# A change to a kernel

A Trainium2 kernel in raw Bass. Each change is traced through the code before it is run; then its result is given, and at the end why.

## The inputs

From the reference program:

~~~python
kernel_name = 'mk_vit_tower_d2_tok_img256_r4_c4d653'
~~~

The reference program's inputs, by name, type and shape:

~~~text
x: float32 [128, 1, 64, 64]
L0_tok_W: float32 [7, 64]
L0_tok_b: float32 [64]
L0_attn_Wk: float32 [64, 64]
L0_attn_bk: float32 [64]
L0_attn_Wq: float32 [64, 64]
L0_attn_bq: float32 [64]
L0_attn_Wv: float32 [64, 64]
L0_attn_bv: float32 [64]
L0_attn_Wr: float32 [64, 64]
L0_attn_br: float32 [64]
L0_ffn_gate_w: float32 [64, 16]
L0_ffn_gate_b: float32 [16]
L0_ffn_w1: float32 [16, 64, 128]
L0_ffn_w2: float32 [16, 64, 128]
L0_ffn_w3: float32 [16, 128, 64]
L1_attn_wqv_w: float32 [1536, 64]
L1_attn_wqv_b: float32 [1536]
L1_attn_wk: float32 [8, 64]
L1_attn_fanin_w: float32 [64, 64]
L1_attn_fanin_b: float32 [64]
L1_ffn_route_id: int32 [64]
L1_ffn_Wi: float32 [128, 64]
L1_ffn_bi: float32 [128]
L1_ffn_Wr: float32 [2, 16, 128, 128]
L1_ffn_br: float32 [2, 16, 128]
L1_ffn_Ws: float32 [2, 1, 128, 128]
L1_ffn_bs: float32 [2, 1, 128]
L1_ffn_Wo: float32 [64, 128]
L1_ffn_bo: float32 [64]
~~~

## The kernel

This version passes the check below. Parts that the changes do not touch are left out, as marked.

~~~python
from contextlib import ExitStack
import numpy as np
import concourse.bass as bass
from concourse import mybir
F32 = mybir.dt.float32
F16 = mybir.dt.float16
I32 = mybir.dt.int32
ALU = mybir.AluOpType
ACT = mybir.ActivationFunctionType
AX = mybir.AxisListType
P = 128
IMGS = 128
S = 64
D = 64
PAIRS = IMGS // 2
HEADS = 8
EXPERTS = 16
HID = 128
EPS = 1e-5
G4 = PAIRS // 4
G8 = PAIRS // 8
ORDER = "DADDADDADDADDADD"
ND, NA = ORDER.count("D"), ORDER.count("A")
W_SCALE = 64.0
LO_SCALE = 2048.0
KA = 96
QK = HEADS * D
# ... lines 28 to 34 left out
    scale = n / to
# ... lines 36 to 38 left out
def wavelet_operators():
    l1, h1 = haar_rows(64)
    l2, h2 = haar_rows(32)
    return np.stack([resize_rows(16) @ l2 @ l1, resize_rows(16) @ h2 @ l1, resize_rows(32) @ l1, resize_rows(32) @ h1])
MAPS = [(0, 0), (1, 0), (0, 1), (1, 1), (3, 2), (2, 3), (3, 3)]
def constants():
# ... lines 45 to 56 left out
                pick[1, 8 * x + g, g, x, y] = 1.0 / LO_SCALE
                pick[2, y, g, x, y] = -1.0
                pick[3, y, g, x, y] = -1.0 / LO_SCALE
    same_head = np.kron(np.eye(16), np.ones((8, 8)))
    rank = np.broadcast_to(EXPERTS - np.arange(EXPERTS), (P, EXPERTS))
    return {
        "c_rows": rows.reshape(P, 64).astype(np.float32),
        "c_cols": cols.reshape(7, 2 * 8 * P).astype(np.float32),
        "c_pick": pick.reshape(P, 8 * P).astype(np.float16),
        "c_head": same_head.astype(np.float32),
        "c_ident": np.eye(P, dtype=np.float32),
        "c_rank": np.ascontiguousarray(rank).astype(np.float32),
    }
def build(nc, a, out, scratch):
    with ExitStack() as ctx:
        def sb(name, shape, dt=F32):
            return ctx.enter_context(nc.sbuf_tensor(name, shape, dt))
        def sem(name):
            return ctx.enter_context(nc.semaphore(name))
        h = sb("h", [P, PAIRS, D])
        xn = sb("xn", [P, PAIRS + 4, D])
        big = sb("big", [P, PAIRS * D])
        big2 = sb("big2", [P, 2 * EXPERTS * (HID + 1)])
        ident = sb("ident", [P, P])
# ... lines 81 to 95 left out
        absd0 = sb("absd0", [P, NA * 1024])
# ... lines 97 to 106 left out
        w12_hi, w12_lo = (absd1[:, 2048 * n:2048 * n + 2048].bitcast(F16).rearrange("p (w e n) -> p w e n", w=2, e=EXPERTS)
                          for n in range(2))
        w3 = absd1[:, 4096:5120].rearrange("p (e o) -> p e o", e=EXPERTS)
        gate = sb("gate", [KA, EXPERTS])
        rank = sb("rank", [P, EXPERTS])
        xs4 = sb("xs4", [P, 4 * D])
        xT4 = sb("xT4", [KA, 512])
        x2 = sb("x2", [P, 2, 512], F16)
        logit = sb("logit", [P, 4, EXPERTS])
        gsc = sb("gsc", [P, 3, 4, EXPERTS])
        gst = sb("gst", [P, 7, 4])
        disp = sb("disp", [P, 2, 4, EXPERTS])
        silu = sb("silu", [P, 2, 512])
        hid = sb("hid", [P, 2, 512])
        yw = sb("yw", [P, 2, 2, 4 * D])
        acc = sb("acc", [P, 4 * D])
        wqv = sb("wqv", [KA, 3 * QK])
        fan = sb("fan", [KA, D])
        wk_diag = sb("wk_diag", [KA, HEADS, D])
# ... lines 126 to 153 left out
        pp = ctx.enter_context(nc.psum_tensor("pp", [P, 8, 512], F32))
        ps = [pp[:, i, :] for i in range(8)]
# ... lines 156 to 175 left out
        B = {n: sem("b_" + n) for n in (
# ... lines 177 to 179 left out
        moe_in = sem("moe_in")
        w12_in = sem("w12_in")
        w12_ready = sem("w12_ready")
        pads = sem("pads")
        C = {n: sem("c_" + n) for n in (
            "xs", "xT_ps", "xT_sb", "xh", "xl", "logit_ps", "logit_sb", "gate", "gap", "tanh", "disp",
            "h1_ps", "h2_ps", "silu", "hid", "y_ps", "yw", "acc", "sum")}
        l1_in = sem("l1_in")
        X = {n: sem("d_" + n) for n in (
            "xs", "wk_in", "consts", "xT_ps", "xT_sb", "xTq", "q_ps", "k_ps", "half", "tb0", "tb1",
# ... lines 190 to 193 left out
        M = {n: sem("e_" + n) for n in (
            "xs", "xT_ps", "xT", "h0_ps", "h0", "sel0", "sel1", "h1_ps", "h1", "h2_ps", "h2", "o_ps", "hb", "fin", "out", "free", "sent")}
        block = ctx.enter_context(nc.Block())
        def layernorm_dve(dve, k):
            step = ln_step[k]
            total, mean, var, sd, r, t = (stat[:, n, :] for n in range(6))
            x = xn[:, 0:PAIRS, :]
            sq = big[:].rearrange("p (n d) -> p n d", d=D)
            dve.tensor_reduce(total, h[:], AX.X, ALU.add).then_inc(step, 1)
            dve.wait_ge(step, 1)
            dve.tensor_scalar(mean, total, 1.0 / D, None, ALU.mult).then_inc(step, 1)
            dve.wait_ge(step, 2)
            dve.tensor_tensor(x, h[:], mean.unsqueeze(2).to_broadcast([P, PAIRS, D]), ALU.subtract).then_inc(step, 1)
            dve.wait_ge(step, 3)
            dve.tensor_tensor(sq, x, x, ALU.mult).then_inc(step, 1)
            dve.wait_ge(step, 4)
            dve.tensor_reduce(total, sq, AX.X, ALU.add).then_inc(step, 1)
            dve.wait_ge(step, 5)
            dve.tensor_scalar(var, total, 1.0 / D, EPS, ALU.mult, ALU.add).then_inc(step, 1)
            dve.wait_ge(ln_sd[k], 1)
            dve.reciprocal(r, sd).then_inc(step, 1)
            dve.wait_ge(step, 7)
            dve.tensor_tensor(t, r, r, ALU.mult).then_inc(step, 1)
            dve.wait_ge(step, 8)
            dve.tensor_tensor(t, t, var, ALU.mult).then_inc(step, 1)
            dve.wait_ge(step, 9)
            dve.tensor_scalar(t, t, -0.5, 1.5, ALU.mult, ALU.add).then_inc(step, 1)
            dve.wait_ge(step, 10)
            dve.tensor_tensor(r, r, t, ALU.mult).then_inc(step, 1)
            dve.wait_ge(step, 11)
            dve.tensor_tensor(x, x, r.unsqueeze(2).to_broadcast([P, PAIRS, D]), ALU.mult).then_inc(xn_ready[k], 1)
        def layernorm_act(act, k):
            act.wait_ge(ln_step[k], 6)
            nc.scalar.activation(stat[:, 3, :], stat[:, 2, :], ACT.Sqrt).then_inc(ln_sd[k], 1)
        ATTN_IN = 16 * 18
        MOE_IN = 16 * 5
        L1_IN = 16 * 5
        MLP_IN = 16 * 6
        PADS = 16
        def ACC(_, g, k):
            return 15 * g + 2 * k + 1 if k >= 0 else 15 * (g - 1) + 2 * (k + 8) + 1
        w12_f = big2[:, 0:PAIRS * D].rearrange("p (w e n) -> p w e n", w=2, e=EXPERTS)
        @block.sync
        def _(sp):
            for k in range(4):
                sp.dma_start(x_all[:, 16 * k:16 * k + 16, :], a["x_rows"][:, 16 * k:16 * k + 16, :]).then_inc(x_in[k], 16)
            sp.dma_start(ident[:], a["c_ident"]).then_inc(attn_in, 16)
            sp.dma_start(same_head[:], a["c_head"]).then_inc(attn_in, 16)
            sp.wait_ge(zeroed, 1)
# ... lines 243 to 259 left out
            for n, w in enumerate(("L0_ffn_w1", "L0_ffn_w2")):
                for b in range(2):
                    sp.dma_start(w12_f[64 * b:64 * b + 64, n, :, :], a[w].rearrange("e d n -> d e n")).then_inc(w12_in, 16)
            sp.wait_ge(pads, PADS)
            sp.dma_start(w3[:], a["L0_ffn_w3"].rearrange("e n o -> n e o")).then_inc(moe_in, 16)
            sp.dma_start(gate[0:D, :], a["L0_ffn_gate_w"]).then_inc(moe_in, 16)
            sp.dma_start(gate[D:D + 1, :], a["L0_ffn_gate_b"].unsqueeze(0)).then_inc(moe_in, 16)
            sp.dma_start(rank[:], a["c_rank"]).then_inc(moe_in, 16)
            sp.dma_start(pick[:].rearrange("p a b -> p (a b)"), a["c_pick"]).then_inc(moe_in, 16)
            sp.dma_start(wqv[0:D, :], a["wqv_t"]).then_inc(l1_in, 16)
            sp.dma_start(wqv[D:D + 1, :], a["L1_attn_wqv_b"].unsqueeze(0)).then_inc(l1_in, 16)
            sp.dma_start(fan[0:D, :], a["fanin_t"]).then_inc(l1_in, 16)
            sp.dma_start(fan[D:D + 1, :], a["L1_attn_fanin_b"].unsqueeze(0)).then_inc(l1_in, 16)
            sp.dma_start(route[:], a["L1_ffn_route_id"].unsqueeze(0)).then_inc(l1_in, 16)
            sp.dma_start(wi[0:D, :], a["wi_t"]).then_inc(mlp_in, 16)
            sp.dma_start(wi[D:D + 1, :], a["L1_ffn_bi"].unsqueeze(0)).then_inc(mlp_in, 16)
            sp.wait_ge(w12_ready, 2)
            sp.dma_start(wc, a["wrb_t"]).then_inc(mlp_in, 16)
            sp.dma_start(ws[:], a["wsb_t"]).then_inc(mlp_in, 16)
# ... lines 279 to 304 left out
            def load_pair(at):
                sp.dma_start(xs1[:, 0:D].unsqueeze(1), xn[:, at, :]).then_inc(X["xs"], 16)
# ... lines 307 to 335 left out
        def _(pe):
# ... lines 337 to 366 left out
            with pe.Fori(0, G8) as g:
# ... lines 368 to 395 left out
                pe.wait_ge(B["att_sb"], g + 1)
                pe.matmul(ps[0], wr_bd[:], att_sb[:], start=True, stop=True).then_inc(B["out_ps"], 1)
                pe.wait_ge(B["out_sb"], g + 1)
                pe.sem_inc(B["xs_free"], 1)
            pe.wait_ge(moe_in, MOE_IN)
            pe.wait_ge(w12_ready, 2)
            pe.wait_ge(pads, PADS)
            def moe_turn(g):
                pe.wait_ge(C["xs"], g + 1)
                for j in range(4):
                    m = D if j else P
                    mm = pe.transpose(ps[6][0:m, P * j:P * j + P], xs4[:, D * j:D * j + m], ident[:])
                mm.then_inc(C["xT_ps"], 1)
            def moe_gate(g):
                pe.wait_ge(C["xT_sb"], g + 1)
                for j in range(4):
                    mm = pe.matmul(ps[7][:, 16 * j:16 * j + 16], xT4[:, P * j:P * j + P], gate[:], start=True, stop=True)
                mm.then_inc(C["logit_ps"], 1)
            def moe_down(g, e, first):
                k = e // 2
                pe.wait_ge(C["hid"], 16 * g + e + 1)
                if e % 2 == 0 and not (first and k < 2):
                    pe.wait_ge(C["yw"], 8 * g + k - 1)
                for j in range(4):
                    mm = pe.matmul(ps[4 + k % 2][:, 256 * (e % 2) + D * j:256 * (e % 2) + D * j + D],
                                   hid[:, e % 2, P * j:P * j + P], w3[:, e, :], start=True, stop=True)
                mm.then_inc(C["y_ps"], 1)
            def moe_group(g, b, first):
                pe.wait_ge(C["xh"], g + 1)
                pe.wait_ge(C["xl"], g + 1)
                for e in range(EXPERTS):
                    if not (first and e < 2):
                        pe.wait_ge(C["silu"], 16 * g + e - 1)
                    for n, done in enumerate(("h1_ps", "h2_ps")):
                        if n and not (first and e < 2):
                            pe.wait_ge(C["hid"], 16 * g + e - 1)
                        pe.matmul(ps[2 * n + e % 2], w12_hi[:, n, e, :], x2[:, b, :], start=True, stop=False)
                        pe.matmul(ps[2 * n + e % 2], w12_lo[:, n, e, :], x2[:, b, :], start=False, stop=True).then_inc(C[done], 1)
                    if e > 0:
                        moe_down(g, e - 1, first)
                    if e == 1:
                        moe_turn(g + 1)
                    if e == 3:
                        moe_gate(g + 1)
                moe_down(g, EXPERTS - 1, first)
            moe_turn(0)
            moe_gate(0)
            for b in range(2):
                moe_group(b, b, b == 0)
            with pe.Fori(1, G4 // 2) as i:
                for b in range(2):
                    moe_group(2 * i + b, b, False)
            pe.wait_ge(l1_in, L1_IN)
            pe.wait_ge(C["acc"], 15 * G4)
            pe.wait_ge(xn_ready[2], 1)
            pe.wait_ge(X["consts"], 2)
            def turn(p, at):
                if at >= 3:
                    pe.wait_ge(X["sum"], p - 3)
                pe.wait_ge(X["xs"], 16 * (p + 1))
                pe.transpose(ps[7][:, 0:P], xs1[:], ident[:]).then_inc(X["xT_ps"], 1)
            def queries(p, at):
                pe.wait_ge(X["xTq"], 2 * p + 2)
                if at >= 1:
                    pe.wait_ge(X["vf"], p - 1)
                pe.matmul(ps[6], xTq[:], wqv[:, 0:QK], start=True, stop=True).then_inc(X["q_ps"], 1)
            def keys(p, odd):
                pe.wait_ge(X["half"], 4 * p + 2)
                pe.matmul(ps[6], xT1[:, odd, :], wk_diag[:].rearrange("p h d -> p (h d)"), start=True, stop=True).then_inc(X["k_ps"], 1)
# ... lines 465 to 501 left out
            def turn_y(p):
                pe.wait_ge(X["y"], p + 1)
                pe.transpose(ps[7][:, 256:256 + P], osb[:, 1, :, :].rearrange("p a d -> p (a d)"), ident[:]).then_inc(X["yT_ps"], 1)
            def fan_in(p):
                pe.wait_ge(X["yT"], p + 1)
                pe.matmul(ps[7][:, 192:256], yT[:], fan[:], start=True, stop=True).then_inc(X["fan_ps"], 1)
# ... lines 508 to 607 left out
        def _(act):
# ... lines 609 to 612 left out
            for o in range(2):
                act.wait_ge(mapw_ps, o + 1)
                nc.scalar.copy(mapw[:, o, :], ps[6 + o]).then_inc(mapw_sb, 1)
            for u in range(4):
                act.wait_ge(rowed_ps, u + 1)
                nc.scalar.copy(rowed[:, :, 16 * u:16 * u + 16, :].rearrange("p o q r -> p q o r"),
                               ps[u].rearrange("p (q o r) -> p q o r", q=16, o=2)).then_inc(rowed_sb, 1)
            layernorm_act(act, 0)
            act.wait_ge(attn_in, ATTN_IN)
            with act.Fori(0, G8) as g:
                act.wait_ge(B["k_ps"], g + 1)
                nc.scalar.activation(kexp[:].rearrange("p a b -> p (a b)"), ps[0], ACT.Identity,
# ... lines 625 to 630 left out
                for b in range(2):
                    half = slice(64 * b, 64 * b + 64)
                    nc.scalar.copy(kT[half, b, :, :].rearrange("p a b -> p (a b)"), ps[3][half, :]).then_inc(B["kT_sb"], 1)
                act.wait_ge(B["qT_ps"], g + 1)
                nc.scalar.copy(qT[:], ps[4]).then_inc(B["qT_sb"], 1)
                act.wait_ge(B["att_ps"], g + 1)
                nc.scalar.copy(att_sb[:], ps[7]).then_inc(B["att_sb"], 1)
            layernorm_act(act, 1)
            act.wait_ge(w12_in, 16 * 4)
            nc.scalar.activation(w12_hi[:].rearrange("p w e n -> p (w e n)"), big2[:, 0:PAIRS * D], ACT.Copy, scale=W_SCALE).then_inc(w12_ready, 1)
            def moe_x(g, b):
                act.wait_ge(C["xT_ps"], g + 1)
                act.wait_ge(C["logit_ps"], g)
                nc.scalar.copy(xT4[0:D, :], ps[6][0:D, :]).then_inc(C["xT_sb"], 1)
                nc.scalar.copy(x2[0:D, b, :], ps[6][0:D, :]).then_inc(C["xh"], 1)
            def moe_group(g, b, first):
                for e in range(EXPERTS):
                    act.wait_ge(C["h1_ps"], 16 * g + e + 1)
                    if not (first and e < 2):
                        act.wait_ge(C["hid"], 16 * g + e - 1)
                    nc.scalar.activation(silu[:, e % 2, :], ps[e % 2], ACT.Silu, scale=1.0 / W_SCALE).then_inc(C["silu"], 1)
                    if e == 2:
                        moe_x(g + 1, 1 - b)
                    if e == 13:
                        act.wait_ge(C["gap"], g + 2)
                        nc.scalar.activation(gst[:, 5, :], gst[:, 4, :], ACT.Tanh, scale=0.5).then_inc(C["tanh"], 1)
            moe_x(0, 0)
            act.wait_ge(C["gap"], 1)
            nc.scalar.activation(gst[:, 5, :], gst[:, 4, :], ACT.Tanh, scale=0.5).then_inc(C["tanh"], 1)
            for b in range(2):
                moe_group(b, b, b == 0)
            with act.Fori(1, G4 // 2) as i:
                for b in range(2):
                    moe_group(2 * i + b, b, False)
            layernorm_act(act, 2)
            def prepare_x(p, odd):
                act.wait_ge(X["xT_ps"], p + 1)
                nc.scalar.copy(xT1[0:D, odd, :], ps[7][0:D, 0:P]).then_inc(X["xT_sb"], 1)
                for image in range(2):
                    at = slice(64 * image, 64 * image + 64)
# ... lines 671 to 678 left out
            def high_k(p):
                act.wait_ge(X["k_ps"], p + 1)
                nc.scalar.activation(qk[:, 1, 0, :], ps[6], ACT.Copy, scale=1.0 / LO_SCALE).then_inc(X["half"], 1)
# ... lines 682 to 686 left out
            def values_f(p, odd):
                act.wait_ge(X["vf_ps"], p + 1)
                nc.scalar.copy(vf[:, odd].rearrange("p i n d -> p (i n d)"), ps[6]).then_inc(X["vf"], 1)
# ... lines 690 to 707 left out
            def turned_attn(p):
                act.wait_ge(X["attq_ps"], p + 1)
                nc.scalar.copy(attq[:].rearrange("p a b -> p (a b)"), ps[6]).then_inc(X["attq"], 1)
            def gate_o(p):
                act.wait_ge(X["o_ps"], p + 1)
                nc.scalar.activation(osb[:, 0, 0, :], ps[7][:, P:P + D], ACT.Tanh, scale=0.851).then_inc(X["tanh"], 1)
            def turned_y(p):
                act.wait_ge(X["yT_ps"], p + 1)
                nc.scalar.activation(yT[0:D, :], ps[7][0:D, 256:256 + P], ACT.Copy, scale=0.5).then_inc(X["yT"], 1)
# ... lines 717 to 781 left out
        def _(dve):
            dve.memset(kT[:], 0.0)
            dve.memset(attn[:, S, :], 0.0).then_inc(pads, 1)
            dve.memset(osb[:], 0.0).then_inc(pads, 1)
            dve.memset(xs1[:], 0.0).then_inc(pads, 1)
            dve.memset(xn[:, PAIRS:, :], 0.0).then_inc(pads, 1)
            for t in (xT4[D:KA, :], xT1[D:KA], xTq[D:KA, :], yT[D:KA, :], gate[D:KA, :], wqv[D:KA, :], fan[D:KA, :], wi[D:KA, :]):
                dve.memset(t, 0.0).then_inc(pads, 1)
            dve.wait_ge(pads, 12)
            for t in (xT4[D:D + 1, :], xT1[D:D + 1], xTq[D:D + 1, :], yT[D:D + 1, :]):
                dve.memset(t, 1.0).then_inc(pads, 1)
            dve.memset(wk_bd[:], 0.0)
            dve.memset(wqv_bd[:], 0.0)
            dve.memset(wr_bd[:], 0.0).then_inc(zeroed, 1)
            dve.wait_ge(tok_in, 16 * 4)
            for u in range(8):
                dve.wait_ge(tok_ps, u + 1)
                dve.tensor_tensor(tok_rows[:, u, :].rearrange("p (c d) -> p c d", d=D),
                                  ps[4 + u % 2].rearrange("p (c d) -> p c d", d=D),
                                  tok_b[:].unsqueeze(1).to_broadcast([P, 8, D]), ALU.add).then_inc(tok_sb, 1)
            dve.wait_ge(h_in, 16)
            dve.wait_ge(tok_out, 16 * 8)
            layernorm_dve(dve, 0)
            dve.wait_ge(attn_in, ATTN_IN)
            with dve.Fori(0, G8) as g:
                kmax, ksum, krec = (kst[:, n, :] for n in range(3))
                dve.wait_ge(B["k_sb"], g + 1)
                dve.tensor_reduce(kmax, kexp[:], AX.X, ALU.max).then_inc(B["kmax"], 1)
                dve.wait_ge(B["kmax"], g + 1)
                dve.tensor_tensor(kexp[:], kexp[:], kmax.unsqueeze(2).to_broadcast([P, 8, D]),
                                  ALU.subtract).then_inc(B["kcen"], 1)
                for u in range(2):
                    dve.wait_ge(B["qv_ps"], 2 * g + u + 1)
# ... lines 815 to 844 left out
                dve.scalar_tensor_tensor(out=hg, in0=ps[0].rearrange("p (n d) -> p n d", d=D), scalar=br2[:, 0:1],
                                         in1=hg, op0=ALU.add, op1=ALU.add).then_inc(B["out_sb"], 1)
            dve.wait_ge(B["out_sb"], G8)
            layernorm_dve(dve, 1)
            dve.wait_ge(w12_ready, 1)
            dve.scalar_tensor_tensor(out=w12_lo[:].rearrange("p w e n -> p (w e n)"), in0=big2[:, 0:PAIRS * D], scalar=W_SCALE,
                                     in1=w12_hi[:].rearrange("p w e n -> p (w e n)"), op0=ALU.mult,
                                     op1=ALU.subtract).then_inc(w12_ready, 1)
            dve.wait_ge(moe_in, MOE_IN)
            GATE = 14
            spread = [P, 4, EXPERTS]
            def low_x(g, b):
                dve.wait_ge(C["xh"], g + 1)
                dve.tensor_tensor(x2[D:P, b, :], ps[6][0:D, :], x2[0:D, b, :], ALU.subtract).then_inc(C["xl"], 1)
            def gating(g, b):
                m1, m2, r1, r2 = (gst[:, n, :] for n in range(4))
                gap, th = gst[:, 4, :], gst[:, 5, :]
                one, two, t = (gsc[:, n, :, :] for n in range(3))
                ranks = rank[:].unsqueeze(1).to_broadcast(spread)
                n = [0]
                def after(ins):
                    n[0] += 1
                    ins.then_inc(C["gate"], 1)
                    dve.wait_ge(C["gate"], GATE * g + n[0])
                def wide(v):
                    return v.unsqueeze(2).to_broadcast(spread)
                dve.wait_ge(C["logit_ps"], g + 1)
                after(dve.tensor_copy(logit[:].rearrange("p j e -> p (j e)"), ps[7][:, 0:64]))
                after(dve.tensor_reduce(m1, logit[:], AX.X, ALU.max))
                yield
                after(dve.tensor_tensor(t, logit[:], wide(m1), ALU.is_equal))
                after(dve.tensor_tensor(t, t, ranks, ALU.mult))
                yield
                after(dve.tensor_reduce(r1, t, AX.X, ALU.max))
                after(dve.tensor_tensor(one, t, wide(r1), ALU.is_equal))
                yield
                after(dve.scalar_tensor_tensor(out=two, in0=one, scalar=-1e30, in1=logit[:], op0=ALU.mult, op1=ALU.add))
                after(dve.tensor_reduce(m2, two, AX.X, ALU.max))
                yield
                dve.tensor_tensor(gap, m2, m1, ALU.subtract).then_inc(C["gap"], 1)
                after(dve.tensor_tensor(t, two, wide(m2), ALU.is_equal))
                after(dve.tensor_tensor(t, t, ranks, ALU.mult))
                yield
                after(dve.tensor_reduce(r2, t, AX.X, ALU.max))
                after(dve.tensor_tensor(two, t, wide(r2), ALU.is_equal))
                yield
                yield
                dve.wait_ge(C["tanh"], g + 1)
                after(dve.tensor_tensor(t, one, two, ALU.subtract))
                after(dve.tensor_tensor(t, t, wide(th), ALU.mult))
                yield
                dve.tensor_tensor(one, one, two, ALU.add).then_inc(C["disp"], 1)
                dve.wait_ge(C["disp"], 3 * g + 1)
                dve.tensor_tensor(one, one, t, ALU.subtract).then_inc(C["disp"], 1)
                dve.wait_ge(C["disp"], 3 * g + 2)
                dve.tensor_scalar(disp[:, b, :, :], one, 0.5, None, ALU.mult).then_inc(C["disp"], 1)
                assert n[0] == GATE
                yield
            def weigh(g, b, k, first):
                dve.wait_ge(C["y_ps"], 16 * g + 2 * k + 2)
                if k == 0:
                    dve.wait_ge(C["disp"], 3 * g + 3)
                if not (first and k < 2):
                    dve.wait_ge(C["acc"], ACC(8 * g + k - 2, g, k - 2))
                dve.tensor_tensor(yw[:, k % 2].rearrange("p e (j o) -> p e j o", j=4),
                                  ps[4 + k % 2].rearrange("p (e j o) -> p e j o", e=2, j=4),
                                  disp[:, b, :, 2 * k:2 * k + 2].rearrange("p j e -> p e j").unsqueeze(3).to_broadcast([P, 2, 4, D]),
                                  ALU.mult).then_inc(C["yw"], 1)
            def moe_group(g, b, first):
                gates = None
                for e in range(EXPERTS):
                    dve.wait_ge(C["h2_ps"], 16 * g + e + 1)
                    dve.wait_ge(C["silu"], 16 * g + e + 1)
                    if not (first and e < 2):
                        dve.wait_ge(C["y_ps"], 16 * g + e - 1)
                    dve.scalar_tensor_tensor(out=hid[:, e % 2, :], in0=ps[2 + e % 2], scalar=1.0 / W_SCALE,
                                             in1=silu[:, e % 2, :], op0=ALU.mult, op1=ALU.mult).then_inc(C["hid"], 1)
                    if e >= 2 and e % 2 == 0:
                        weigh(g, b, e // 2 - 1, first)
                    if e == 3:
                        low_x(g + 1, 1 - b)
                    if e == 5:
                        gates = gating(g + 1, 1 - b)
                    if e >= 6 and gates is not None:
                        next(gates, None)
                weigh(g, b, 7, first)
                for _ in gates:
                    pass
            low_x(0, 0)
            for _ in gating(0, 0):
                pass
            for b in range(2):
                moe_group(b, b, b == 0)
            with dve.Fori(1, G4 // 2) as i:
                for b in range(2):
                    moe_group(2 * i + b, b, False)
            dve.wait_ge(C["sum"], G4)
            layernorm_dve(dve, 2)
            dve.memset(wk_diag[D:KA], 0.0)
            dve.wait_ge(l1_in, L1_IN)
            dve.tensor_scalar(wqv[:, 0:QK], wqv[:, 0:QK], LO_SCALE, None, ALU.mult).then_inc(X["consts"], 1)
            dve.wait_ge(X["wk_in"], 16)
            dve.scalar_tensor_tensor(out=wk_diag[0:D], in0=wk_b, scalar=LO_SCALE,
                                     in1=ident[0:D, 0:D].unsqueeze(1).to_broadcast([D, HEADS, D]),
                                     op0=ALU.mult, op1=ALU.mult).then_inc(X["consts"], 1)
            def low(p, kind):
                dve.wait_ge(X["half"], 4 * p + 2 * kind + 1)
                dve.scalar_tensor_tensor(out=qk[:, kind, 1, :], in0=qk[:, kind, 0, :], scalar=-LO_SCALE, in1=ps[6],
                                         op0=ALU.mult, op1=ALU.add).then_inc(X["half"], 1)
            def reciprocals(p):
                dve.wait_ge(X["exp"], p + 1)
                dve.wait_ge(X["attk"], p)
                dve.reciprocal(zst[:, 1, :], zst[:, 0, :]).then_inc(X["zr"], 1)
# ... lines 958 to 962 left out
            def finish(p, slot):
                dve.wait_ge(X["fan_ps"], p + 1)
                dve.tensor_tensor(h[:, slot, :], ps[7][:, 192:256].unsqueeze(1), h[:, slot, :], ALU.add).then_inc(X["sum"], 1)
# ... lines 966 to 1016 left out
            with dve.Fori(0, G4 // 2) as i:
# ... lines 1018 to 1024 left out
                for b in range(2):
                    dve.wait_ge(M["o_ps"], 2 * i + b + 1)
                    dve.wait_ge(M["hb"], 2 * i + b + 1)
                    dve.wait_ge(M["sent"], i + 1)
                    dve.tensor_tensor(fin[:, b, :], ps[4 * b][:, 0:4 * D], hb[:, b, :], ALU.add).then_inc(M["fin"], 1)
        @block.gpsimd
        def _(pool):
            pool.wait_ge(xn_ready[0], 1)
            with pool.Fori(0, G8) as g:
                pool.wait_ge(B["xs_free"], g + 1)
                nc.gpsimd.tensor_copy(xs8[:].rearrange("p (n d) -> p n d", d=D), xn[:, bass.ts(g, 8), :]).then_inc(B["xs"], 1)
            def load_x(g, at):
                if at is not None:
                    pool.wait_ge(C["xT_ps"], g)
                nc.gpsimd.tensor_copy(xs4[:].rearrange("p (n d) -> p n d", d=D), xn[:, at or slice(0, 4), :]).then_inc(C["xs"], 1)
            def moe_group(g, here, following):
                load_x(g + 1, following)
                for k in range(8):
                    pool.wait_ge(C["yw"], 8 * g + k + 1)
                    for n in range(2):
                        if k == 0 and n == 0:
                            pool.wait_ge(C["sum"], g)
                            nc.gpsimd.tensor_tensor(acc[:], yw[:, 0, 0, :], yw[:, 0, 1, :], ALU.add).then_inc(C["acc"], 1)
                        elif k > 0:
                            pool.wait_ge(C["acc"], 15 * g + 2 * k - 1 + n)
                            nc.gpsimd.tensor_tensor(acc[:], acc[:], yw[:, k % 2, n, :], ALU.add).then_inc(C["acc"], 1)
                pool.wait_ge(C["acc"], 15 * g + 15)
                hg = h[:, here, :]
                nc.gpsimd.tensor_tensor(hg, hg, acc[:].rearrange("p (n d) -> p n d", d=D), ALU.add).then_inc(C["sum"], 1)
            pool.wait_ge(xn_ready[1], 1)
            load_x(0, None)
            for b in range(2):
                moe_group(b, slice(4 * b, 4 * b + 4), slice(4 * b + 4, 4 * b + 8))
            with pool.Fori(1, G4 // 2) as i:
                for b in range(2):
                    moe_group(2 * i + b, bass.ds(8 * i + 4 * b, 4), bass.ds(8 * i + 4 * b + 4, 4))
            pool.wait_ge(xn_ready[2], 1)
            nc.gpsimd.tensor_tensor(h[:], h[:], xn[:, 0:PAIRS, :], ALU.add).then_inc(X["hx"], 1)
            def batch(s, p, odd, b, at):
                x = absd[b]
                pool.wait_ge(X["abs"], NA * (s + 1))
                for m, w in enumerate((32, 16, 8, 4, 2)):
                    if m:
                        pool.wait_ge(X["tree"], 5 * s + m)
                    nc.gpsimd.tensor_tensor(x[:, :, 0:w], x[:, :, 0:w], x[:, :, w:2 * w], ALU.add).then_inc(X["tree"], 1)
                pool.wait_ge(X["tree"], 5 * s + 5)
                if at >= 2:
                    pool.wait_ge(X[f"spread{b}"], 16 * 8 * (p - 1))
                nc.gpsimd.tensor_tensor(score[:, odd, b, 16 * ND:256].unsqueeze(2), x[:, :, 0:1], x[:, :, 1:2],
                                        ALU.add).then_inc(X["pooled"], 1)
# ... lines 1075 to 1105 left out
def kernel(**inputs):
# ... lines 1107 to 1121 left out
    a = {n: nc.dram_tensor("in_" + n, v.shape, mybir.dt.from_np(v.dtype), kind="ExternalInput").ap() for n, v in f.items()}
    out = nc.dram_tensor("out", (IMGS, S, D), F32, kind="ExternalOutput").ap()
    scratch = nc.dram_tensor("token_rows", (IMGS * S, D), F32, kind="Internal").ap()
# ... lines 1125 to 1128 left out
~~~

## The check

Each version is built for the chip and then run in the instruction-level simulator with its race detector on. The run must end, and the outputs must be finite and agree with the reference within bounds. A version can fail by a data race, a semaphore race, a deadlock, NaN or inf, wrong values, a read of memory that it has not written, or a refusal by the build. The simulator fills memory that was never written with NaN and refuses most reads of bytes that still belong to an earlier tile.

## Change 1, to the kernel above

~~~diff
--- before.py
+++ after.py
@@ -57,12 +57,17 @@
                 pick[1, 8 * x + g, g, x, y] = 1.0 / LO_SCALE
                 pick[2, y, g, x, y] = -1.0
                 pick[3, y, g, x, y] = -1.0 / LO_SCALE
+    both = np.zeros((2, 32, 8, 2, 64))
+    for e in range(EXPERTS):
+        both[0, e, e // 2, e % 2] = 1.0
+        both[1, e, e // 2, e % 2] = 1.0 / LO_SCALE
     same_head = np.kron(np.eye(16), np.ones((8, 8)))
     rank = np.broadcast_to(EXPERTS - np.arange(EXPERTS), (P, EXPERTS))
     return {
         "c_rows": rows.reshape(P, 64).astype(np.float32),
         "c_cols": cols.reshape(7, 2 * 8 * P).astype(np.float32),
         "c_pick": pick.reshape(P, 8 * P).astype(np.float16),
+        "c_both": both.reshape(64, 8 * P).astype(np.float16),
         "c_head": same_head.astype(np.float32),
         "c_ident": np.eye(P, dtype=np.float32),
         "c_rank": np.ascontiguousarray(rank).astype(np.float32),
@@ -74,7 +79,7 @@
         def sem(name):
             return ctx.enter_context(nc.semaphore(name))
         h = sb("h", [P, PAIRS, D])
-        xn = sb("xn", [P, PAIRS + 4, D])
+        xn = sb("xn", [P, PAIRS + 8, D])
         big = sb("big", [P, PAIRS * D])
         big2 = sb("big2", [P, 2 * EXPERTS * (HID + 1)])
         ident = sb("ident", [P, P])
@@ -116,10 +121,14 @@
         gsc = sb("gsc", [P, 3, 4, EXPERTS])
         gst = sb("gst", [P, 7, 4])
         disp = sb("disp", [P, 2, 4, EXPERTS])
-        silu = sb("silu", [P, 2, 512])
-        hid = sb("hid", [P, 2, 512])
-        yw = sb("yw", [P, 2, 2, 4 * D])
-        acc = sb("acc", [P, 4 * D])
+        both = sb("both", [64, 8, P], F16)
+        gT = sb("gT", [64, 512], F16)
+        eye2 = sb("eye2", [P, D])
+        yw = sb("yw", [P, 2, 512])
+        hid = absd0[:, 0:2048].rearrange("p (a n) -> p a n", a=4)
+        silu = absd0[:, 2048:3072].rearrange("p (a n) -> p a n", a=2)
+        gB = absd0[:, 3072:4096].rearrange("p (a n) -> p a n", a=2)
+        acc = absd0[:, 4096:5120].rearrange("p (a n) -> p a n", a=2)
         wqv = sb("wqv", [KA, 3 * QK])
         fan = sb("fan", [KA, D])
         wk_diag = sb("wk_diag", [KA, HEADS, D])
@@ -183,7 +192,7 @@
         pads = sem("pads")
         C = {n: sem("c_" + n) for n in (
             "xs", "xT_ps", "xT_sb", "xh", "xl", "logit_ps", "logit_sb", "gate", "gap", "tanh", "disp",
-            "h1_ps", "h2_ps", "silu", "hid", "y_ps", "yw", "acc", "sum")}
+            "gT_ps", "gT", "gb_ps", "gb", "h1_ps", "h2_ps", "silu", "hid", "y_ps", "yw", "acc", "fin_ps", "sum", "eye2")}
         l1_in = sem("l1_in")
         X = {n: sem("d_" + n) for n in (
             "xs", "wk_in", "consts", "xT_ps", "xT_sb", "xTq", "q_ps", "k_ps", "half", "tb0", "tb1",
@@ -226,12 +235,11 @@
             act.wait_ge(ln_step[k], 6)
             nc.scalar.activation(stat[:, 3, :], stat[:, 2, :], ACT.Sqrt).then_inc(ln_sd[k], 1)
         ATTN_IN = 16 * 18
-        MOE_IN = 16 * 5
+        MOE_IN = 16 * 6
         L1_IN = 16 * 5
+        GATE = 14
         MLP_IN = 16 * 6
-        PADS = 16
-        def ACC(_, g, k):
-            return 15 * g + 2 * k + 1 if k >= 0 else 15 * (g - 1) + 2 * (k + 8) + 1
+        PADS = 17
         w12_f = big2[:, 0:PAIRS * D].rearrange("p (w e n) -> p w e n", w=2, e=EXPERTS)
         @block.sync
         def _(sp):
@@ -265,6 +273,7 @@
             sp.dma_start(gate[0:D, :], a["L0_ffn_gate_w"]).then_inc(moe_in, 16)
             sp.dma_start(gate[D:D + 1, :], a["L0_ffn_gate_b"].unsqueeze(0)).then_inc(moe_in, 16)
             sp.dma_start(rank[:], a["c_rank"]).then_inc(moe_in, 16)
+            sp.dma_start(both[:].rearrange("p a b -> p (a b)"), a["c_both"]).then_inc(moe_in, 16)
             sp.dma_start(pick[:].rearrange("p a b -> p (a b)"), a["c_pick"]).then_inc(moe_in, 16)
             sp.dma_start(wqv[0:D, :], a["wqv_t"]).then_inc(l1_in, 16)
             sp.dma_start(wqv[D:D + 1, :], a["L1_attn_wqv_b"].unsqueeze(0)).then_inc(l1_in, 16)
@@ -400,6 +409,7 @@
             pe.wait_ge(moe_in, MOE_IN)
             pe.wait_ge(w12_ready, 2)
             pe.wait_ge(pads, PADS)
+            pe.wait_ge(C["eye2"], 1)
             def moe_turn(g):
                 pe.wait_ge(C["xs"], g + 1)
                 for j in range(4):
@@ -411,42 +421,77 @@
                 for j in range(4):
                     mm = pe.matmul(ps[7][:, 16 * j:16 * j + 16], xT4[:, P * j:P * j + P], gate[:], start=True, stop=True)
                 mm.then_inc(C["logit_ps"], 1)
-            def moe_down(g, e, first):
-                k = e // 2
-                pe.wait_ge(C["hid"], 16 * g + e + 1)
-                if e % 2 == 0 and not (first and k < 2):
-                    pe.wait_ge(C["yw"], 8 * g + k - 1)
+            def moe_weights(g, b):
+                pe.wait_ge(C["disp"], 3 * g + 3)
+                pe.wait_ge(C["gb"], 8 * g)
                 for j in range(4):
-                    mm = pe.matmul(ps[4 + k % 2][:, 256 * (e % 2) + D * j:256 * (e % 2) + D * j + D],
-                                   hid[:, e % 2, P * j:P * j + P], w3[:, e, :], start=True, stop=True)
+                    mm = pe.transpose(ps[7][0:16, P * j:P * j + P], disp[:, b, j, :], ident[:])
+                mm.then_inc(C["gT_ps"], 1)
+            def moe_spread(g, k):
+                if k == 0:
+                    pe.wait_ge(C["gT"], 2 * g + 2)
+                elif k == 3:
+                    pe.wait_ge(C["gate"], GATE * (g + 1) + 1)
+                else:
+                    pe.wait_ge(C["gb"], 8 * g + k)
+                pe.matmul(ps[7], both[:, k, :], gT[:], start=True, stop=True).then_inc(C["gb_ps"], 1)
+            def moe_down(n, k, first):
+                pe.wait_ge(C["hid"], 2 * n + 2)
+                if not first:
+                    pe.wait_ge(C["yw"], n - 1)
+                for e in range(2):
+                    mm = pe.matmul(ps[4 + k % 2][64 * e:64 * e + 64, :], w3[:, 2 * k + e, :], hid[:, 2 * (k % 2) + e, :],
+                                   start=True, stop=True)
                 mm.then_inc(C["y_ps"], 1)
-            def moe_group(g, b, first):
+            def moe_sum(g, b, turned):
+                pe.wait_ge(C["acc"], 7 * (g + 1))
+                pe.wait_ge(C["xT_sb"], turned)
+                pe.wait_ge(C["xh"], turned)
+                pe.wait_ge(C["xl"], turned)
+                for j in range(4):
+                    mm = pe.matmul(ps[6][:, D * j:D * j + D], acc[:, b, P * j:P * j + P], eye2[:], start=True, stop=True)
+                mm.then_inc(C["fin_ps"], 1)
+            def moe_group(g, b, first, second=False):
                 pe.wait_ge(C["xh"], g + 1)
                 pe.wait_ge(C["xl"], g + 1)
-                for e in range(EXPERTS):
-                    if not (first and e < 2):
-                        pe.wait_ge(C["silu"], 16 * g + e - 1)
-                    for n, done in enumerate(("h1_ps", "h2_ps")):
-                        if n and not (first and e < 2):
-                            pe.wait_ge(C["hid"], 16 * g + e - 1)
-                        pe.matmul(ps[2 * n + e % 2], w12_hi[:, n, e, :], x2[:, b, :], start=True, stop=False)
-                        pe.matmul(ps[2 * n + e % 2], w12_lo[:, n, e, :], x2[:, b, :], start=False, stop=True).then_inc(C[done], 1)
-                    if e > 0:
-                        moe_down(g, e - 1, first)
-                    if e == 1:
+                for k in range(8):
+                    n = 8 * g + k
+                    for e in range(2):
+                        if not (first and k == 0):
+                            pe.wait_ge(C["silu"], 2 * n + e - 1)
+                        pe.matmul(ps[e], w12_hi[:, 0, 2 * k + e, :], x2[:, b, :], start=True, stop=False)
+                        pe.matmul(ps[e], w12_lo[:, 0, 2 * k + e, :], x2[:, b, :], start=False, stop=True).then_inc(C["h1_ps"], 1)
+                        if not (first and k == 0):
+                            pe.wait_ge(C["hid"], 2 * n + e - 1)
+                        pe.matmul(ps[2 + e], w12_hi[:, 1, 2 * k + e, :], x2[:, b, :], start=True, stop=False)
+                        pe.matmul(ps[2 + e], w12_lo[:, 1, 2 * k + e, :], x2[:, b, :], start=False, stop=True).then_inc(C["h2_ps"], 1)
+                    moe_spread(g, k)
+                    if not (first and k == 0):
+                        moe_down(n - 1, (k - 1) % 8, first and k < 3)
+                    if k == 0:
+                        if not (first or second):
+                            pe.wait_ge(C["sum"], g - 1)
                         moe_turn(g + 1)
-                    if e == 3:
+                    if k == 2:
+                        pe.wait_ge(C["gb"], 8 * g + 3)
                         moe_gate(g + 1)
-                moe_down(g, EXPERTS - 1, first)
+                        if not first:
+                            moe_sum(g - 1, 1 - b, g + 2)
+                    if k == 7:
+                        moe_weights(g + 1, 1 - b)
             moe_turn(0)
             moe_gate(0)
-            for b in range(2):
-                moe_group(b, b, b == 0)
+            moe_weights(0, 0)
+            moe_group(0, 0, True)
+            moe_group(1, 1, False, True)
             with pe.Fori(1, G4 // 2) as i:
                 for b in range(2):
                     moe_group(2 * i + b, b, False)
+            moe_down(8 * G4 - 1, 7, False)
+            moe_sum(G4 - 1, 1, G4 + 1)
             pe.wait_ge(l1_in, L1_IN)
-            pe.wait_ge(C["acc"], 15 * G4)
+            pe.wait_ge(C["sum"], G4)
+            pe.wait_ge(C["gT"], 2 * G4 + 2)
             pe.wait_ge(xn_ready[2], 1)
             pe.wait_ge(X["consts"], 2)
             def turn(p, at):
@@ -618,6 +663,8 @@
                 nc.scalar.copy(rowed[:, :, 16 * u:16 * u + 16, :].rearrange("p o q r -> p q o r"),
                                ps[u].rearrange("p (q o r) -> p q o r", q=16, o=2)).then_inc(rowed_sb, 1)
             layernorm_act(act, 0)
+            act.wait_ge(w12_in, 16 * 4)
+            nc.scalar.activation(w12_hi[:].rearrange("p w e n -> p (w e n)"), big2[:, 0:PAIRS * D], ACT.Copy, scale=W_SCALE).then_inc(w12_ready, 1)
             act.wait_ge(attn_in, ATTN_IN)
             with act.Fori(0, G8) as g:
                 act.wait_ge(B["k_ps"], g + 1)
@@ -636,27 +683,38 @@
                 act.wait_ge(B["att_ps"], g + 1)
                 nc.scalar.copy(att_sb[:], ps[7]).then_inc(B["att_sb"], 1)
             layernorm_act(act, 1)
-            act.wait_ge(w12_in, 16 * 4)
-            nc.scalar.activation(w12_hi[:].rearrange("p w e n -> p (w e n)"), big2[:, 0:PAIRS * D], ACT.Copy, scale=W_SCALE).then_inc(w12_ready, 1)
             def moe_x(g, b):
                 act.wait_ge(C["xT_ps"], g + 1)
                 act.wait_ge(C["logit_ps"], g)
                 nc.scalar.copy(xT4[0:D, :], ps[6][0:D, :]).then_inc(C["xT_sb"], 1)
                 nc.scalar.copy(x2[0:D, b, :], ps[6][0:D, :]).then_inc(C["xh"], 1)
+            def moe_weights(g):
+                act.wait_ge(C["gT_ps"], g + 1)
+                act.wait_ge(C["gb_ps"], 8 * g)
+                nc.scalar.activation(gT[0:16, :], ps[7][0:16, :], ACT.Copy, scale=1.0 / LO_SCALE).then_inc(C["gT"], 1)
             def moe_group(g, b, first):
-                for e in range(EXPERTS):
-                    act.wait_ge(C["h1_ps"], 16 * g + e + 1)
-                    if not (first and e < 2):
-                        act.wait_ge(C["hid"], 16 * g + e - 1)
-                    nc.scalar.activation(silu[:, e % 2, :], ps[e % 2], ACT.Silu, scale=1.0 / W_SCALE).then_inc(C["silu"], 1)
-                    if e == 2:
+                for k in range(8):
+                    n = 8 * g + k
+                    for e in range(2):
+                        act.wait_ge(C["h1_ps"], 2 * n + e + 1)
+                        if not (first and k == 0):
+                            act.wait_ge(C["hid"], 2 * n + e - 1)
+                        nc.scalar.activation(silu[:, e, :], ps[e], ACT.Silu, scale=1.0 / W_SCALE).then_inc(C["silu"], 1)
+                    act.wait_ge(C["gb_ps"], n + 1)
+                    if not (first and k < 2):
+                        act.wait_ge(C["yw"], n - 1)
+                    nc.scalar.copy(gB[:, k % 2, :], ps[7]).then_inc(C["gb"], 1)
+                    if k == 0:
                         moe_x(g + 1, 1 - b)
-                    if e == 13:
+                    if k == 5:
                         act.wait_ge(C["gap"], g + 2)
                         nc.scalar.activation(gst[:, 5, :], gst[:, 4, :], ACT.Tanh, scale=0.5).then_inc(C["tanh"], 1)
+                    if k == 7:
+                        moe_weights(g + 1)
             moe_x(0, 0)
             act.wait_ge(C["gap"], 1)
             nc.scalar.activation(gst[:, 5, :], gst[:, 4, :], ACT.Tanh, scale=0.5).then_inc(C["tanh"], 1)
+            moe_weights(0)
             for b in range(2):
                 moe_group(b, b, b == 0)
             with act.Fori(1, G4 // 2) as i:
@@ -782,12 +840,13 @@
         def _(dve):
             dve.memset(kT[:], 0.0)
             dve.memset(attn[:, S, :], 0.0).then_inc(pads, 1)
+            dve.memset(gT[:], 0.0).then_inc(pads, 1)
             dve.memset(osb[:], 0.0).then_inc(pads, 1)
             dve.memset(xs1[:], 0.0).then_inc(pads, 1)
             dve.memset(xn[:, PAIRS:, :], 0.0).then_inc(pads, 1)
             for t in (xT4[D:KA, :], xT1[D:KA], xTq[D:KA, :], yT[D:KA, :], gate[D:KA, :], wqv[D:KA, :], fan[D:KA, :], wi[D:KA, :]):
                 dve.memset(t, 0.0).then_inc(pads, 1)
-            dve.wait_ge(pads, 12)
+            dve.wait_ge(pads, 13)
             for t in (xT4[D:D + 1, :], xT1[D:D + 1], xTq[D:D + 1, :], yT[D:D + 1, :]):
                 dve.memset(t, 1.0).then_inc(pads, 1)
             dve.memset(wk_bd[:], 0.0)
@@ -802,7 +861,12 @@
             dve.wait_ge(h_in, 16)
             dve.wait_ge(tok_out, 16 * 8)
             layernorm_dve(dve, 0)
+            dve.wait_ge(w12_ready, 1)
+            dve.scalar_tensor_tensor(out=w12_lo[:].rearrange("p w e n -> p (w e n)"), in0=big2[:, 0:PAIRS * D], scalar=W_SCALE,
+                                     in1=w12_hi[:].rearrange("p w e n -> p (w e n)"), op0=ALU.mult,
+                                     op1=ALU.subtract).then_inc(w12_ready, 1)
             dve.wait_ge(attn_in, ATTN_IN)
+            dve.tensor_tensor(eye2[:], ident[:, 0:D], ident[:, D:P], ALU.add).then_inc(C["eye2"], 1)
             with dve.Fori(0, G8) as g:
                 kmax, ksum, krec = (kst[:, n, :] for n in range(3))
                 dve.wait_ge(B["k_sb"], g + 1)
@@ -846,12 +910,7 @@
                                          in1=hg, op0=ALU.add, op1=ALU.add).then_inc(B["out_sb"], 1)
             dve.wait_ge(B["out_sb"], G8)
             layernorm_dve(dve, 1)
-            dve.wait_ge(w12_ready, 1)
-            dve.scalar_tensor_tensor(out=w12_lo[:].rearrange("p w e n -> p (w e n)"), in0=big2[:, 0:PAIRS * D], scalar=W_SCALE,
-                                     in1=w12_hi[:].rearrange("p w e n -> p (w e n)"), op0=ALU.mult,
-                                     op1=ALU.subtract).then_inc(w12_ready, 1)
             dve.wait_ge(moe_in, MOE_IN)
-            GATE = 14
             spread = [P, 4, EXPERTS]
             def low_x(g, b):
                 dve.wait_ge(C["xh"], g + 1)
@@ -897,47 +956,66 @@
                 dve.wait_ge(C["disp"], 3 * g + 1)
                 dve.tensor_tensor(one, one, t, ALU.subtract).then_inc(C["disp"], 1)
                 dve.wait_ge(C["disp"], 3 * g + 2)
-                dve.tensor_scalar(disp[:, b, :, :], one, 0.5, None, ALU.mult).then_inc(C["disp"], 1)
+                dve.tensor_scalar(disp[:, b, :, :], one, 0.5 * LO_SCALE, None, ALU.mult).then_inc(C["disp"], 1)
                 assert n[0] == GATE
                 yield
-            def weigh(g, b, k, first):
-                dve.wait_ge(C["y_ps"], 16 * g + 2 * k + 2)
+            def low_weights(g):
+                dve.wait_ge(C["gT"], 2 * g + 1)
+                dve.scalar_tensor_tensor(out=gT[32:48, :], in0=gT[0:16, :], scalar=-LO_SCALE, in1=ps[7][0:16, :],
+                                         op0=ALU.mult, op1=ALU.add).then_inc(C["gT"], 1)
+            def weigh(g, b, k, at):
+                dve.wait_ge(C["y_ps"], 8 * g + k + 1)
+                dve.wait_ge(C["gb"], 8 * g + k + 1)
                 if k == 0:
-                    dve.wait_ge(C["disp"], 3 * g + 3)
-                if not (first and k < 2):
-                    dve.wait_ge(C["acc"], ACC(8 * g + k - 2, g, k - 2))
-                dve.tensor_tensor(yw[:, k % 2].rearrange("p e (j o) -> p e j o", j=4),
-                                  ps[4 + k % 2].rearrange("p (e j o) -> p e j o", e=2, j=4),
-                                  disp[:, b, :, 2 * k:2 * k + 2].rearrange("p j e -> p e j").unsqueeze(3).to_broadcast([P, 2, 4, D]),
-                                  ALU.mult).then_inc(C["yw"], 1)
-            def moe_group(g, b, first):
+                    if at >= 2:
+                        dve.wait_ge(C["fin_ps"], g - 1)
+                    out = acc[:, b, :]
+                else:
+                    if not (at == 0 and k < 3):
+                        dve.wait_ge(C["acc"], 7 * g + k - 2 if k > 2 else 7 * g)
+                    out = yw[:, k % 2, :]
+                dve.tensor_tensor(out, ps[4 + k % 2], gB[:, k % 2, :], ALU.mult).then_inc(C["yw"], 1)
+            def add_up(g, at):
+                dve.wait_ge(C["fin_ps"], g + 1)
+                hg = h[:, at, :]
+                dve.tensor_tensor(hg, ps[6][:, 0:4 * D].rearrange("p (n d) -> p n d", d=D), hg, ALU.add).then_inc(C["sum"], 1)
+            def moe_group(g, b, last, at):
                 gates = None
-                for e in range(EXPERTS):
-                    dve.wait_ge(C["h2_ps"], 16 * g + e + 1)
-                    dve.wait_ge(C["silu"], 16 * g + e + 1)
-                    if not (first and e < 2):
-                        dve.wait_ge(C["y_ps"], 16 * g + e - 1)
-                    dve.scalar_tensor_tensor(out=hid[:, e % 2, :], in0=ps[2 + e % 2], scalar=1.0 / W_SCALE,
-                                             in1=silu[:, e % 2, :], op0=ALU.mult, op1=ALU.mult).then_inc(C["hid"], 1)
-                    if e >= 2 and e % 2 == 0:
-                        weigh(g, b, e // 2 - 1, first)
-                    if e == 3:
+                for k in range(8):
+                    n = 8 * g + k
+                    for e in range(2):
+                        dve.wait_ge(C["h2_ps"], 2 * n + e + 1)
+                        dve.wait_ge(C["silu"], 2 * n + e + 1)
+                        if not (at == 0 and k < 2):
+                            dve.wait_ge(C["y_ps"], n - 1)
+                        dve.scalar_tensor_tensor(out=hid[:, 2 * (k % 2) + e, :], in0=ps[2 + e], scalar=1.0 / W_SCALE,
+                                                 in1=silu[:, e, :], op0=ALU.mult, op1=ALU.mult).then_inc(C["hid"], 1)
+                        if gates is not None and k >= 3:
+                            next(gates, None)
+                    if not (at == 0 and k == 0):
+                        weigh(g if k else g - 1, b if k else 1 - b, (k - 1) % 8, at if k else at - 1)
+                    if k == 0:
                         low_x(g + 1, 1 - b)
-                    if e == 5:
+                    if k == 2:
                         gates = gating(g + 1, 1 - b)
-                    if e >= 6 and gates is not None:
-                        next(gates, None)
-                weigh(g, b, 7, first)
-                for _ in gates:
-                    pass
+                        next(gates)
+                    if k == 3 and at >= 1:
+                        add_up(g - 1, last)
+                    if k == 7:
+                        for _ in gates:
+                            pass
+                        low_weights(g + 1)
             low_x(0, 0)
             for _ in gating(0, 0):
                 pass
+            low_weights(0)
             for b in range(2):
-                moe_group(b, b, b == 0)
+                moe_group(b, b, slice(4 * b - 4, 4 * b), b)
             with dve.Fori(1, G4 // 2) as i:
                 for b in range(2):
-                    moe_group(2 * i + b, b, False)
+                    moe_group(2 * i + b, b, bass.ds(8 * i + 4 * b - 4, 4), 2)
+            weigh(G4 - 1, 1, 7, 2)
+            add_up(G4 - 1, slice(4 * G4 - 4, 4 * G4))
             dve.wait_ge(C["sum"], G4)
             layernorm_dve(dve, 2)
             dve.memset(wk_diag[D:KA], 0.0)
@@ -1033,31 +1111,26 @@
             with pool.Fori(0, G8) as g:
                 pool.wait_ge(B["xs_free"], g + 1)
                 nc.gpsimd.tensor_copy(xs8[:].rearrange("p (n d) -> p n d", d=D), xn[:, bass.ts(g, 8), :]).then_inc(B["xs"], 1)
-            def load_x(g, at):
-                if at is not None:
+            def load_x(g, at, first):
+                if not first:
                     pool.wait_ge(C["xT_ps"], g)
-                nc.gpsimd.tensor_copy(xs4[:].rearrange("p (n d) -> p n d", d=D), xn[:, at or slice(0, 4), :]).then_inc(C["xs"], 1)
-            def moe_group(g, here, following):
-                load_x(g + 1, following)
-                for k in range(8):
+                nc.gpsimd.tensor_copy(xs4[:].rearrange("p (n d) -> p n d", d=D), xn[:, at, :]).then_inc(C["xs"], 1)
+            def moe_group(g, b, following):
+                for k in range(1, 8):
                     pool.wait_ge(C["yw"], 8 * g + k + 1)
-                    for n in range(2):
-                        if k == 0 and n == 0:
-                            pool.wait_ge(C["sum"], g)
-                            nc.gpsimd.tensor_tensor(acc[:], yw[:, 0, 0, :], yw[:, 0, 1, :], ALU.add).then_inc(C["acc"], 1)
-                        elif k > 0:
-                            pool.wait_ge(C["acc"], 15 * g + 2 * k - 1 + n)
-                            nc.gpsimd.tensor_tensor(acc[:], acc[:], yw[:, k % 2, n, :], ALU.add).then_inc(C["acc"], 1)
-                pool.wait_ge(C["acc"], 15 * g + 15)
-                hg = h[:, here, :]
-                nc.gpsimd.tensor_tensor(hg, hg, acc[:].rearrange("p (n d) -> p n d", d=D), ALU.add).then_inc(C["sum"], 1)
+                    if k > 1:
+                        pool.wait_ge(C["acc"], 7 * g + k - 1)
+                    nc.gpsimd.tensor_tensor(acc[:, b, :], acc[:, b, :], yw[:, k % 2, :], ALU.add).then_inc(C["acc"], 1)
+                    if k == 2:
+                        load_x(g + 2, following, False)
             pool.wait_ge(xn_ready[1], 1)
-            load_x(0, None)
+            load_x(0, slice(0, 4), True)
+            load_x(1, slice(4, 8), False)
             for b in range(2):
-                moe_group(b, slice(4 * b, 4 * b + 4), slice(4 * b + 4, 4 * b + 8))
+                moe_group(b, b, slice(4 * b + 8, 4 * b + 12))
             with pool.Fori(1, G4 // 2) as i:
                 for b in range(2):
-                    moe_group(2 * i + b, bass.ds(8 * i + 4 * b, 4), bass.ds(8 * i + 4 * b + 4, 4))
+                    moe_group(2 * i + b, b, bass.ds(8 * i + 4 * b + 8, 4))
             pool.wait_ge(xn_ready[2], 1)
             nc.gpsimd.tensor_tensor(h[:], h[:], xn[:, 0:PAIRS, :], ALU.add).then_inc(X["hx"], 1)
             def batch(s, p, odd, b, at):
~~~

### Trace

1. Hunks in diff order.
- `constants`: new `both`, exported as `c_both`, 64 x 1024 fp16.
- `xn`: `PAIRS + 4` becomes `PAIRS + 8`.
- Tiles: new `both`, `gT`, `eye2`; `yw` reshaped; `hid`, `silu`, `gB`, `acc` become views of `absd0`.
- Semaphores: `gT_ps`, `gT`, `gb_ps`, `gb`, `fin_ps`, `eye2`.
- Constants: `MOE_IN` 6, `PADS` 17, `ACC` removed, `GATE` moved.
- SP: one DMA for `both`.
- PE: `moe_weights`, `moe_spread`, `moe_down`, `moe_sum`; banks 4 to 7.
- ACT: `w12_hi` conversion moved ahead of attention; `gT` and `gB` copies.
- DVE: `gT` memset, `w12_lo` moved, `eye2`, `low_weights`, `weigh`, `add_up`.
- Pool: seven adds per group; `load_x` runs two groups ahead.

2. Counts. `pads`: attn, gT, osb, xs1, xn give 5, eight memsets give 13, four ones give 17. Both waits agree. `moe_in` gets w3, gate, gate bias, rank, both, pick: six. Views of `absd0` end at 5120; `ORDER` holds five A, so NA*1024 = 5120. Removed tiles free 13312 bytes against 8448 added, so space shrinks.

3. Is the arithmetic right? `disp` is 2048w. ACT writes `gT[0:16]` = fp16(w). DVE writes `gT[32:48]` = 2048w - 2048*hi. `both` has 1 in rows 0..15 and 1/2048 in rows 32..47, so bank 7 gets w of expert 2k on partitions 0..63 and of 2k+1 above. Rows 16..31 and 48..63 of `gT` come from the memset, and PE waits `pads` 17 before using them. `moe_down` puts expert e at partitions 64e. `eye2` has a 1 at p%64, so `moe_sum` adds the two halves and turns them to [token, d]. Column 128j+t is token t of pair j throughout, matching `h`. Values agree.

4. Operand legality. `low_weights` has SBUF input at partition 0, one PSUM input at 0, SBUF output at 32. `add_up` and `weigh` each take one PSUM input. Pool touches only `acc`, `yw`, `xs4`, `xn`. PE outputs are fp32, at most 512 columns. The two halves of `moe_down` occupy different quadrants, so the Trainium skill's PSUM page leaves each `start=True` clearing only its own. Legal.

5. Banks 0..3. For n=8g+k, PE waits `silu` 2n+e-1 and `hid` 2n+e-1. The reader of iteration n-1 posts 2(n-1)+e+1, the same number. `silu` buffer reuse has the same `hid` number. `hid` slot 2*(k%2)+e was read by down(n-2), which posts `y_ps` n-1: the DVE wait.

6. Banks 4, 5 and `gB`. down(n) waits `yw` n-1, posted by weigh(n-2). First trips: down(0) and down(1) skip; down(2) at k=3 waits 1. ACT's `gB[k%2]` write waits `yw` n-1 too. weigh(n) waits `y_ps` n+1 and `gb` n+1. At g=1, k=0 DVE runs weigh(0,0,7): `y_ps` 8 from PE's down(7) in that same iteration, `gb` 8, `acc` 5. All are issued earlier or independently.

7. `yw` and `acc`. weigh k=3 of g=0 waits `acc` 1, Pool's k=1 read of `yw[1]`. weigh k=1 of g waits 7g, covering k=7 of g-1; k=2 also waits 7g. Pool at k waits `yw` 8g+k+1 and, for k > 1, `acc` 7g+k-1. `acc[b]` is rewritten at g=2 after `fin_ps` 1, which is moe_sum(0). The reader is covered.

8. Bank 7. Is a reader ever overwritten? Order is transpose of weights, gT copy, low, spread 0, 1, 2, logits, spread 3..7. Spread 0 waits `gT` 2g+2, both readers. Spread k waits `gb` 8g+k, the copy of k-1. The gate waits `gb` 8g+3. Spread 3 waits `gate` 14(g+1)+1, exactly the logits copy. `moe_weights(g+1)` waits `gb` 8(g+1) and `disp` 3(g+1)+3. ACT overwrites `gT` after `gb_ps` 8(g+1), so spread 7 has read it. Increments of `gT` by ACT and DVE alternate through these waits.

9. Deadlock around the gate. PE k=3 waits DVE's copy at the end of DVE k=2. DVE needs `y_ps` from down(n-1), issued in PE k=2 before `gb` 8g+3. ACT's k=2 copy needs `yw` n-1, done at DVE k=1. `xT_sb` g+2 comes from ACT at k=0. The gap stage is reached at k=4, e=1; tanh runs at ACT k=5; DVE asks for it at k=6, e=0. `disp` ends at k=6, e=1. PE k=7 issues h2 and down(6) before waiting `disp`. ACT then posts `gT` 2g+3, and DVE answers. No cycle.

10. Bank 6. turn(g+1) at k=0 waits `sum` g-1, which is add_up(g-2). moe_sum(g-1) waits `xT_sb`, `xh`, `xl` g+2, all three readers. For g=1 no sum has been written, and `moe_gate(1)` waited `xT_sb` 2. The tail `moe_sum(G4 - 1, ...)` has no `sum` 15 wait, yet moe_sum(14) wrote the bank and add_up(14) reads it. It does wait `acc` 112, hence Pool's last add, hence `yw` 128, hence DVE's final weigh, which follows add_up(14) on the queue. The Trainium skill states VectorE is strict FIFO, and the passing `zeroed` increment after three memsets leans on the same completion order. Covered.

11. Pool loads. load(g+2) waits `xT_ps` g+2, from turn(g+1). g=15 reads `xn` 68..71, below 72 and memset. turn(16) needs `xs` 17, posted in g=14. `h` slots: g=1 adds 0..3, g=2i+b adds from 8i+4b-4, the tail 60..63. Each once.

12. Tail. `gT` 34 = 2*17, since low_weights(16) runs; `sum` reaches 16. Layernorm 2 follows it on DVE.

13. Moved w12 conversion. `w12_hi` waits `w12_in` 64 and `w12_lo` waits `w12_ready` 1, so both sources are written. PE's old wait on `w12_ready` 2 implied attention was over; now `xs` 1 behind `xn_ready[1]` supplies that. The `wc` DMA still follows both readers of `big2`. Whether attention tiles lie in `absd1`, or SP delays the w12 load, is in lines left out; likewise other users of `absd0`. The printed w3 load already writes `absd1` behind `pads`, with no printed wait on attention.

14. Weighing. No printed line gives a fault. The riskiest access is the tail write of bank 6 against add_up(14), closed by `pe.wait_ge(C["acc"], 7 * (g + 1))`. The residual risk is hidden aliasing of `absd0` and `absd1`. The forecast is a pass.

Verdict before the run: it passes the check (chance of passing: 80 in 100).

### Result

The version passed the check. It also gave the right result on a Trainium2 chip.

## Why change 1 passed

A near version deadlocked:

~~~text
DeadlockException: Deadlock detected!
simulate(): machine quiescent with 30 timeline(s) still parked — deadlock:
  core 0 I-118: parked on SemWait { wait: SyncWait { sync_type: semaphore, id: 185, ant_name: Some("c_sum"), wait_mode: sem_ge_imm, wait_value: Some(16), wait_reg: None }, receive_overhead_ns: 0 }
  core 0 I-1633: parked on SemWait { wait: SyncWait { sync_type: semaphore, id: 164, ant_name: Some("c_xT_sb"), wait_mode: sem_ge_imm, wait_value: Some(18), wait_reg: None }, receive_overhead_ns: 12 }
[cut]
~~~

From that version to this one:

~~~diff
--- before.py
+++ after.py
@@ -444,9 +444,9 @@
                                    start=True, stop=True)
                 mm.then_inc(C["y_ps"], 1)
-            def moe_sum(g, b):
+            def moe_sum(g, b, turned):
                 pe.wait_ge(C["acc"], 7 * (g + 1))
-                pe.wait_ge(C["xT_sb"], g + 3)
-                pe.wait_ge(C["xh"], g + 3)
-                pe.wait_ge(C["xl"], g + 3)
+                pe.wait_ge(C["xT_sb"], turned)
+                pe.wait_ge(C["xh"], turned)
+                pe.wait_ge(C["xl"], turned)
                 for j in range(4):
                     mm = pe.matmul(ps[6][:, D * j:D * j + D], acc[:, b, P * j:P * j + P], eye2[:], start=True, stop=True)
@@ -477,5 +477,5 @@
                         moe_gate(g + 1)
                         if not first:
-                            moe_sum(g - 1, 1 - b)
+                            moe_sum(g - 1, 1 - b, g + 2)
                     if k == 7:
                         moe_weights(g + 1, 1 - b)
@@ -489,5 +489,5 @@
                     moe_group(2 * i + b, b, False)
             moe_down(8 * G4 - 1, 7, False)
-            moe_sum(G4 - 1, 1)
+            moe_sum(G4 - 1, 1, G4 + 1)
             pe.wait_ge(l1_in, L1_IN)
             pe.wait_ge(C["sum"], G4)
~~~

The easiest place to break is the last call, `moe_sum(G4 - 1, 1, G4 + 1)`. `moe_sum` overwrites bank 6, so it must wait until the latest turn in that bank has been read.

Inside the loop the latest turn is `moe_turn(g + 1)`. Its readers bring `xT_sb`, `xh` and `xl` to g+2, and `moe_sum(g - 1, 1 - b, g + 2)` asks for that. After the loop no further turn is issued. ACT runs `moe_x(0, 0)` and then `moe_x(g + 1, 1 - b)` for g = 0 to 15, which is 17 increments. `low_x` likewise gives 17. The call asks for `G4 + 1` = 17, which is reached.

The near version waited `g + 3` inside `moe_sum`. For the loop call that is the same g+2, but for the tail call it is 15 + 3 = 18. The message shows I-1633 parked on `c_xT_sb` at 18. In the printed code only the tail call asks for 18: the loop calls and `moe_gate` ask for at most 17. Without that sum `fin_ps` stays at 15, the last `add_up` never runs and `sum` stays at 15. That fits I-118 parked on `c_sum` at 16.

The rule comes from the code's counts and the message: a wait must not exceed the increments ever issued. Bank 6's earlier sum is also protected at the tail, through `acc` 112 and the DVE queue order.

The trace in hindsight. The forecast was right. Steps 5 to 8 and 10 carry it by matching reuses of a bank or buffer to their readers' counts, and step 9 by finding no cycle. One gap: step 10 checks the tail call only for `acc` 112, and step 12 tallies `gT` 34 and `sum` 16. Neither compares the tail's `xT_sb`, `xh` and `xl` wait of 17 with the 17 increments issued, which is the exact place where the near version hung. Step 13 left open the hidden users of `absd0` and `absd1` and a possible delay of the w12 load; the check found no fault there, and the chip run gave the right result.

To carry over. When a helper called inside a loop that runs one group ahead is also called after the loop, recompute each wait for the tail call and compare it with the total number of increments ever issued.
